# A change to a kernel

A Trainium2 kernel in Tile. Each change is traced through the code before it is run; then its result is given, and at the end why.

## The reference

~~~python
import numpy as np
import jax
import jax.numpy as jnp
def _softmax(x, axis=-1):
    return jax.nn.softmax(x, axis=axis)
def _gelu(x):
    return jax.nn.gelu(x, approximate=True)
def _silu(x):
    return jax.nn.silu(x)
def _sigmoid(x):
    return jax.nn.sigmoid(x)
def _layernorm(x, axis=-1, eps=1e-05):
    m = jnp.mean(x, axis=axis, keepdims=True)
    v = jnp.var(x, axis=axis, keepdims=True)
    return (x - m) / jnp.sqrt(v + eps)
def _scatter_add(tgt, idx, src, axis=0):
    return tgt.at[idx].add(src)
def _segment_sum(src, seg, n):
    return jax.ops.segment_sum(src, seg, n)
kernel_name = 'mk_gnn_preln_d1_gnn_r8_ca77dd'
def setup_inputs(seed: int=0):
    np.random.seed(seed)
    _w = jnp.asarray
    def _rec_inputs():
        import jax
        import jax.numpy as jnp
        _gk = jax.random.key(seed)
        x = -0.000202 + 1 * jax.random.normal(jax.random.fold_in(_gk, 1), (6250, 128), jnp.float32)
        src = jax.random.randint(jax.random.fold_in(_gk, 2), (200000,), 0, 6250, jnp.int32)
        dst = jnp.minimum((6250 * jax.random.uniform(jax.random.fold_in(_gk, 3), (200000,)) ** 2.0).astype(jnp.int32), 49999)
        _o = jnp.argsort(dst, stable=True)
        src = src[_o]
        dst = dst[_o]
        edge_attr_20 = jax.random.uniform(jax.random.fold_in(_gk, 11), (200000, 20), jnp.float32, 0.0, 1)
        edge_weight1 = jax.random.uniform(jax.random.fold_in(_gk, 13), (200000, 1), jnp.float32, 0.0, 1)
        return (x, src, dst, edge_attr_20, edge_weight1)
    x, src, dst, edge_attr_20, edge_weight1 = _rec_inputs()
    def _L0_gnn_setup():
        import jax, jax.numpy as jnp
        import numpy as np
        N_ATOMS = 6250
        N_PAIRS = 200000
        F = 128
        NF = 128
        RBF = 20
        LOG2 = float(np.log(2.0))
        def shifted_softplus(x):
            return jax.nn.softplus(x) - LOG2
        key = jax.random.key(seed)
        ks = jax.random.split(key, 12)
        inv = lambda n: 1.0 / np.sqrt(n)
        return {'atomic_embedding': jax.random.normal(ks[0], (N_ATOMS, F), jnp.float32), 'pair_indices': jax.random.randint(ks[1], (2, N_PAIRS), 0, N_ATOMS, jnp.int32), 'f_ij': jax.random.uniform(ks[2], (N_PAIRS, RBF), jnp.float32), 'f_ij_cutoff': jax.random.uniform(ks[3], (N_PAIRS, 1), jnp.float32), 'W_in': jax.random.normal(ks[4], (F, NF), jnp.float32) * inv(F), 'W_f1': jax.random.normal(ks[5], (RBF, NF), jnp.float32) * inv(RBF), 'b_f1': jnp.zeros((NF,), jnp.float32), 'W_f2': jax.random.normal(ks[6], (NF, NF), jnp.float32) * inv(NF), 'b_f2': jnp.zeros((NF,), jnp.float32), 'W_o1': jax.random.normal(ks[7], (NF, F), jnp.float32) * inv(NF), 'b_o1': jnp.zeros((F,), jnp.float32), 'W_o2': jax.random.normal(ks[8], (F, F), jnp.float32) * inv(F), 'b_o2': jnp.zeros((F,), jnp.float32)}
    _L0_gnn_all = _L0_gnn_setup()
    _L0_gnn_in = {k: v for k, v in _L0_gnn_all.items() if k in ('W_in', 'W_f1', 'b_f1', 'W_f2', 'b_f2', 'W_o1', 'b_o1', 'W_o2', 'b_o2')}
    del _L0_gnn_all
    return {'x': x, 'src': src, 'dst': dst, 'edge_attr_20': edge_attr_20, 'edge_weight1': edge_weight1, 'L0_gnn_W_in': _L0_gnn_in['W_in'], 'L0_gnn_W_f1': _L0_gnn_in['W_f1'], 'L0_gnn_b_f1': _L0_gnn_in['b_f1'], 'L0_gnn_W_f2': _L0_gnn_in['W_f2'], 'L0_gnn_b_f2': _L0_gnn_in['b_f2'], 'L0_gnn_W_o1': _L0_gnn_in['W_o1'], 'L0_gnn_b_o1': _L0_gnn_in['b_o1'], 'L0_gnn_W_o2': _L0_gnn_in['W_o2'], 'L0_gnn_b_o2': _L0_gnn_in['b_o2']}
def reference(x, src, dst, edge_attr_20, edge_weight1, L0_gnn_W_in, L0_gnn_W_f1, L0_gnn_b_f1, L0_gnn_W_f2, L0_gnn_b_f2, L0_gnn_W_o1, L0_gnn_b_o1, L0_gnn_W_o2, L0_gnn_b_o2):
    import jax
    import jax.numpy as jnp
    def _L0_gnn_ref(atomic_embedding, pair_indices, f_ij, f_ij_cutoff, W_in, W_f1, b_f1, W_f2, b_f2, W_o1, b_o1, W_o2, b_o2):
        import jax, jax.numpy as jnp
        import numpy as np
        N_ATOMS = 6250
        N_PAIRS = 200000
        F = 128
        NF = 128
        RBF = 20
        LOG2 = float(np.log(2.0))
        def shifted_softplus(x):
            return jax.nn.softplus(x) - LOG2
        idx_i = pair_indices[0]
        idx_j = pair_indices[1]
        x = atomic_embedding @ W_in
        W_ij = shifted_softplus(f_ij @ W_f1 + b_f1) @ W_f2 + b_f2
        W_ij = W_ij * f_ij_cutoff
        x_ij = x[idx_j] * W_ij
        out = jax.ops.segment_sum(x_ij, idx_i, num_segments=N_ATOMS)
        return shifted_softplus(out @ W_o1 + b_o1) @ W_o2 + b_o2
    edge_index = jnp.stack([src, dst])
    h = jnp.maximum(_layernorm(x, axis=-1), 0.0)
    x = x + _L0_gnn_ref(h, edge_index, edge_attr_20, edge_weight1, L0_gnn_W_in, L0_gnn_W_f1, L0_gnn_b_f1, L0_gnn_W_f2, L0_gnn_b_f2, L0_gnn_W_o1, L0_gnn_b_o1, L0_gnn_W_o2, L0_gnn_b_o2)
    return x
_drawn_inputs = setup_inputs
def setup_inputs(seed=0):
    import zlib
    import numpy as np
    out = dict(_drawn_inputs(seed))
    spreads = {'L0_gnn_b_f1': (0.0, 0.1),
     'L0_gnn_b_f2': (0.0, 0.1),
     'L0_gnn_b_o1': (0.0, 0.1),
     'L0_gnn_b_o2': (0.0, 0.1)}
    factors = {}
    for name, (base, spread) in spreads.items():
        noise = np.random.default_rng([zlib.crc32(name.encode()), seed]).standard_normal(out[name].shape)
        drawn = base * np.exp(spread * noise) if base else spread * noise
        out[name] = jnp.asarray(drawn.astype(out[name].dtype))
    for name, factor in factors.items():
        out[name] = (out[name] * factor).astype(out[name].dtype)
    return out
~~~

## The kernel

This version passes the check below. Parts that the changes do not touch are left out, as marked.

~~~python
from contextlib import ExitStack
import concourse.bass as bass
import concourse.tile as tile
from concourse import mybir
from concourse._compat import with_exitstack
F32 = mybir.dt.float32
BF16 = mybir.dt.bfloat16
I32 = mybir.dt.int32
I16 = mybir.dt.int16
F16 = mybir.dt.float16
AF = mybir.ActivationFunctionType
ALU = mybir.AluOpType
# ... lines 13 to 17 left out
P = 128
SC = 1024
SEG = 512
# ... lines 21 to 23 left out
SLOTS = GRP * CAP + OVC
# ... lines 25 to 27 left out
RND = 8
RKQ = 8
ULAG = 5
AT = {
    "pm": (1, "D2"), "rem1": (2, "DM"), "rem2": (2, "DR"), "ext": (2, "AX"), "p0": (3, "PE2"), "p1": (3, "PE2"),
    "p2": (4, "PE1"), "p3": (4, "PE1"), "o0": (4, "A0"), "o1": (4, "A0"), "o2": (5, "L"), "o3": (5, "A0"),
    "over_pe": (1, "PE1"), "over_out": (1, "PE1"), "over_idx": (5, "DM"), "over_dg": (6, "L"), "over_row": (6, "PE2"),
    "over_eq": (1, "D0"), "over_sum": (8, "PE2"), "over_copy": (1, "A0"), "over_ji": (2, "DM"), "over_int": (3, "AX"),
    "so0": (-3, "D2"), "so1": (-2, "D2"), "so2": (-1, "DR"), "evac": (1, "DM"), "unit": (0, "PE2"), "rk_group": (-6, "DR"),
    "rk_local": (-3, "D2"), "rk_count": (-5, "PE2"), "rk_own": (-4, "D0"), "rk_over": (-2, "PE2"), "rk_slot": (-1, "D1"),
    "stat": (-1, "D2"), "rs0": (0, "AX"), "norm": (0, "D2"), "tp": (1, "PE2"), "relu": (2, "AE"), "mm": (2, "PE1"),
    "x1": (3, "L"), "rm": (3, "D0"), "x2": (3, "A2"), "x3": (4, "D2"), "fmax": (-4, "D2"), "f1": (0, "A1"),
    "f2": (0, "D2"), "f3": (1, "A2"), "f4": (1, "D2"), "l_eq": (1, "DM"), "l_count": (2, "PE2"), "l_dup": (1, "D0"),
    "l_scan": (1, "D0"), "l_before": (1, "PE2"), "l_index": (1, "D0"), "l_id": (2, "DR"), "l_place": (4, "PE2"),
    "l_take": (1, "D0"), "l_dg": (0, "AE"), "l_same": (1, "D0"), "l_sum": (1, "PE2"), "l_copy": (1, "AE"),
    "l_ji": (1, "DM"), "l_int": (4, "L"),
}
UCLASS = 0
LSHIFT = 0
MAGIC = 12582912.0
BIG = 1024
SW = 16
# ... lines 50 to 55 stand in the diff
TAIL_AHEAD = 5
WIN = 21
WSEG = 256
HB = 64
NR = 3 * WIN
NACC = 4
FPARTS = ((0, 3), (3, 2), (5, 1))
CQ = 16
EARLY_N = 256
ZMAX = 60.0
@with_exitstack
def tile_gnn(ctx: ExitStack, tc: tile.TileContext, x, fB, cT, srcT, srcr, srci, dstr, win_, wf1, wf2, bias, bo1c, wo1,
             wo2, consts, ident, cmap, out, n_edges):
    nc = tc.nc
    N = out.shape[0]
    NP = x.shape[0]
    NB, RB, BE = fB.shape
    EP = NB * BE
    KF = 6 * RB
    K1 = KF + 3
    FE = RB * BE // P
    NSC = EP // SC
    HALF = NSC // 2
    spread = big(NSC)
    NCH = -(-n_edges // P)
    NQ = -(-NCH // 4)
    NPT = NP // P
    groups = node_groups(NP)
    tgroups = [(g * 512, min(4, (NP - g * 512) // P)) for g in range(-(-NP // 512))]
    NG = len(groups)
    caps = base_caps(NP, NSC)
# ... lines 87 to 95 stand in the diff
    uslots = unit_slots(rounds)
    units = {i for us in uslots for i in us}
    mbufs = [max(len(qs) + sum(q > qs[-1] and (q + 3 if q + 4 in units else q + 4 + s // 2) <= us[s] for q in mpq) for qs, us in zip(rounds, uslots))
             for s in range(4)]
    splain = [q for q in range(NQ) if q not in mpi]
    plain = {q: n for n, q in enumerate(splain)}
    NS = len(splain)
    LB, LE = listed(NS) if spread else (0, 0)
    CE = min(128, EP // P) if spread else EP // P
    CB = min(4 * NS + 64, EP // P) if spread else 0
    lend = splain[LE - 1] if LE else 0
    scat = [0] * (NQ + 60)
    for q in splain:
# ... lines 109 to 114 stand in the diff
    for q in mpq[1::2] + mpq[-1:] * (len(mpq) % 2):
        scat[q + 10] += 1
    RET = max(120, sum(scat) - 64)
    ret_at = min(i for i in range(len(scat)) if sum(scat[:i + 1]) >= RET)
    cp = ctx.enter_context(tc.tile_pool(name="cp", bufs=1))
    dp = ctx.enter_context(tc.tile_pool(name="dp", bufs=1, space=DRAM))
    pg = ctx.enter_context(tc.tile_pool(name="pg", bufs=2))
    edge = ctx.enter_context(ExitStack())
    ld = edge.enter_context(tc.tile_pool(name="ld", bufs=3))
    wk = edge.enter_context(tc.tile_pool(name="wk", bufs=2))
    sp_ = edge.enter_context(tc.tile_pool(name="sp", bufs=4))
    ps = edge.enter_context(tc.tile_pool(name="ps", bufs=2, space=PSUM))
    accs = []
    for k in range(NACC):
        a_ = dp.tile([ACC_R + LR, P], F32, name=f"acc{k}")
        accs.append(a_)
    tab = dp.tile([NP * 3, P], BF16, name="tab")
    reld = dp.tile([NSC, SC], BF16, name="reld")
    src16 = dp.tile([NSC, SC], I16, name="src16")
    fsd = dp.tile([NB, 3, RB * BE], BF16, name="fsd")
    dropd = dp.tile([P, EP // P], BF16, name="dropd")
    con = cp.tile([P, 16], F32, name="con")
    fmax = cp.tile([P, NB], F32, name="fmax")
    zcol = cp.tile([P, 4], F32, name="zcol")
    loads = {}
    st = {}
    fst = {}
    idt = cp.tile([P, P], F32, name="idt")
    win_sb = cp.tile([P, P], F32, name="win_sb")
    w1f = wk.tile([K1, P], F32, tag="a", name="w1f")
    w2 = cp.tile([P, P], F32, name="w2")
    bf = wk.tile([P, P], F32, tag="dg", name="bf", bufs=1)
    bo2b = cp.tile([P, P], F32, name="bo2b")
    bo1_sb = cp.tile([P, 1], F32, name="bo1_sb")
    nbo1 = cp.tile([P, 1], F32, name="nbo1")
    srcT_sb = cp.tile([P, EP // P], I16, name="srcT_sb")
# ... lines 151 to 157 stand in the diff
    tri = cp.tile([P, P], BF16, name="tri")
    bigi = cp.tile([P, P], BF16, name="bigi")
    iotp = cp.tile([P, SLOTS], F16, name="iotp")
    onesb = cp.tile([P, P], BF16, name="onesb")
    onesf = cp.tile([P, P], F32, name="onesf")
    dropT = cp.tile([P, EP // P], BF16, name="dropT")
    exts = []
    for i in range(2):
        ext_ = cp.tile([P, 4 * RKQ, 3], BF16, name=f"ext{i}")
        exts.append(ext_)
    mos = []
    for i in range(2):
        mo_ = cp.tile([P, PW + 1], BF16, name=f"mo{i}")
        mos.append(mo_)
    rowid = con[:, 0:1]
    wgt = con[:, 1:2]
    wgt2 = con[:, 2:3]
    trash = con[:, 3:4]
    half = con[:, 4:5]
    lane = con[:, 13:14]
    off = con[:, 14:15]
    def zero_piece(eng, k, j, parts=1):
        v = accs[k][:ACC_R].rearrange("(p t) f -> p (t f)", p=P).rearrange("p (r e) -> r p e", r=ZR)
# ... lines 181 to 190 stand in the diff
    def wide(t, T):
        return t.rearrange("p (h t) f -> p h (t f)", t=min(T, 2))
    def nodes(t, o, T):
        return t[:, o:o + T * P].rearrange("f (h p t) -> f h t p", p=P, t=min(T, 2))
    def tiles(t, T):
        return t[:, :T].rearrange("f (h t) p -> f h t p", t=min(T, 2))
    pst = {}
    def xt_load(g):
        o, T = groups[g]
        t_ = ld.tile([P, 2, P], F32, tag="xt", name="xt", bufs=2)
        nc.sync.dma_start(wide(t_[:, :T], T), rows(x, o, T))
        pst["x", g] = t_
    def prep_stat(g):
        o, T = groups[g]
        bn = wk.tile([P, 4, 6], F32, tag="bn", name="bn", bufs=1)
        mv = wk.tile([P, 4, 2], F32, tag="mv", name="mv", bufs=1)
        for t in range(T):
            nc.vector.bn_stats(bn[:, t], pst["x", g][:, t])
        for t in range(T):
            nc.vector.bn_aggr(mv[:, t], bn[:, t])
        var = wk.tile([P, 4], F32, tag="var", name="var", bufs=1)
# ... lines 212 to 273 left out
    def fb_load(b):
        t_ = ld.tile([P, FE], F32, tag="fb", name="fb", bufs=2)
        nc.sync.dma_start(t_, fB[b].rearrange("r e -> (r e)").rearrange("(p e) -> p e", p=P))
        fst[b] = {"f": t_}
# ... lines 278 to 314 left out
    def s1_pe(q):
# ... lines 316 to 319 left out
        st.setdefault(q, {})["z"] = z
    def s1_exp(q):
        a = wk.tile([P, 512], F32, tag="e", name="a", bufs=3)
        nc.scalar.activation(a, st[q]["z"], AF.Exp)
        st[q]["a"] = a
    def s1_ln(q):
        a = st[q]["a"]
        nc.scalar.activation(a, a, AF.Ln, bias=half, scale=0.5)
    def s1_oh(q):
        if q % 2 == 0:
# ... lines 330 to 333 left out
            late["oh"] = oh
        st[q]["oh"] = late["oh"]
    sbs = {}
    def sb_load(k):
        qs = splain[2 * k:2 * k + 2]
        t_ = ld.tile([P, 2 * SEG], I16, tag="sb", name="sb", bufs=4)
        for j, q in enumerate(qs):
            if j and q == qs[0] + 1 and q % 2:
                continue
            n = 2 if j == 0 and len(qs) > 1 and qs[1] == q + 1 and q % 2 == 0 else 1
            o = q % 2 * SEG
            nc.sync.dma_start(t_[:, j * SEG:(j + n) * SEG],
                              src16[q // 2:q // 2 + 1, o:o + n * SEG].to_broadcast([P, n * SEG]))
        sbs[k] = t_
    def plainq(q):
        return q not in mpi and not LB <= plain[q] < LE
    def s1_eq(q):
        if not plainq(q):
            return
        n = plain[q]
        eq = wk.tile([P, 4, P], F32, tag="eq", name="eq", bufs=2)
        v = sbs[n // 2][:, n % 2 * SEG:(n % 2 + 1) * SEG]
        for b in range(2):
            nc.vector.tensor_tensor(eq[:, 2 * b:2 * b + 2],
                                    v[:, 2 * b * P:2 * (b + 1) * P].rearrange("p (i t) -> p t i", t=2),
                                    srcT_sb[:, n * 4 + 2 * b:n * 4 + 2 * b + 2].unsqueeze(2).to_broadcast([P, 2, P]),
                                    op=ALU.is_equal)
# ... lines 361 to 367 stand in the diff
        nc.vector.tensor_tensor(eq, sbs.pop(k).rearrange("p (b i t) -> p b i t", b=4, t=2),
                                srcT_sb[:, n * 4:n * 4 + 8].rearrange("p (b t) -> p b t", t=2).unsqueeze(2)
                                .to_broadcast([P, 4, P, 2]), op=ALU.is_equal)
        lst["eq", k] = eq
    def l_count(g):
        t = ps.tile([P, 512], F32, tag="B", name="lcnt", bufs=4)
        for k in range(2):
            eq = lst.pop(("eq", 2 * g + k))
            for c in range(8):
                nc.tensor.matmul(t[:, 8 * k + c:8 * k + c + 1], eq[:, c // 2, :, c % 2], wgtb, start=True, stop=True)
        lst["cnt", g] = t
    def l_dup(w, g):
        if g == 0:
            lst["dup", w] = sp_.tile([P, 4 * SW], F32, tag="ldup", name="ldup", bufs=2)
        gg = (LB + SW * w) // 4 + g
        nc.vector.tensor_scalar(lst["dup", w][:, 16 * g:16 * g + 16], lst.pop(("cnt", gg))[:, :16], wgt2, None,
                                op0=ALU.is_ge)
    def l_scan(w):
        dup = lst["dup", w]
        j = sp_.tile([P, 4 * SW], F32, tag="lj", name="lj", bufs=1)
        nc.vector.tensor_tensor_scan(j, dup, dup, 0.0, op0=ALU.add, op1=ALU.max)
        jd = sp_.tile([P, 4 * SW], BF16, tag="ljd", name="ljd", bufs=1)
        nc.vector.tensor_tensor(jd, j, dup, op=ALU.mult)
        tot = sp_.tile([P, 1], BF16, tag="ltot", name="ltot", bufs=1)
        nc.vector.tensor_copy(tot, j[:, 4 * SW - 1:])
        lst["j", w], lst["jd", w], lst["tot", w] = j, jd, tot
# ... lines 394 to 397 left out
    def l_index(w):
        n0 = 4 * (LB + SW * w)
        dup, j, pre = lst.pop(("dup", w)), lst.pop(("j", w)), lst.pop(("pre", w))[:, 0:1]
        row = sp_.tile([P, 4 * SW], F32, tag="lrow", name="lrow", bufs=1)
        nc.vector.tensor_scalar(row, j, pre, None, op0=ALU.add)
        oh = sp_.tile([P, P + LCAP + 1], BF16, tag="loh", name="loh", bufs=1)
        nc.vector.tensor_scalar(oh[:, :P + LCAP], iotl, pre, None, op0=ALU.is_equal)
        bad = sp_.tile([P, 4 * SW], F32, tag="lbad", name="lbad", bufs=1)
        nc.vector.tensor_scalar(bad, row, float(P), None, op0=ALU.is_gt)
# ... lines 407 to 411 left out
        ji = sp_.tile([P, 4 * SW], I32, tag="lji", name="lji", bufs=2)
        nc.vector.tensor_tensor(ji, row, srcT_sb[:, n0:n0 + 4 * SW], op=ALU.max)
        nc.vector.tensor_tensor(dropT[:, n0:n0 + 4 * SW], bad, dup, op=ALU.mult)
        lst["ji", w], lst["oh", w] = ji, oh
    def l_id(w):
        n0 = 4 * (LB + SW * w)
        jd = lst.pop(("jd", w))
        own = sp_.tile([P, LCAP], F32, tag="lown", name="lown", bufs=1)
        t = wk.tile([P, 4 * SW], BF16, tag="lsel", name="lsel", bufs=1)
        for k in range(LCAP):
            nc.vector.scalar_tensor_tensor(t, jd, float(k + 1), srcT_sb[:, n0:n0 + 4 * SW], op0=ALU.is_equal,
                                           op1=ALU.mult, accum_out=own[:, k:k + 1])
        two = sp_.tile([P, LCAP, 2], BF16, tag="ltwo", name="ltwo", bufs=1)
# ... lines 425 to 436 left out
    def l_load(j):
        t_ = wk.tile([P, NACC, P], F32, tag="lm", name="lm", bufs=2)
        lst["m", j] = t_
        for k in range(NACC):
            o = l_base(j)
            nc.sync.dma_start(t_[:, k], accs[k][o:o + P, :])
    def l_start(j):
        mp["L", j] = {"so": idl[:, j:j + 1]}
    def l_dg(j):
        dg = wk.tile([P, P], F32, tag="ldg", name="ldg", bufs=1)
        nc.scalar.mul(dg, idt, idl[:, j:j + 1])
        mp["L", j]["dg"] = dg
    def l_same(j):
        eq = wk.tile([P, P], F32, tag="leq", name="leq", bufs=1)
        nc.vector.tensor_scalar(eq, mp["L", j].pop("row")[:, :P], idl[:, j:j + 1], None, op0=ALU.is_equal)
        mp["L", j]["eq"] = eq
    def l_sum(j):
        t = ps.tile([P, 512], F32, tag="B", name="lsum", bufs=4)
        for k in range(NACC):
            nc.tensor.matmul(t[:, :P], mp["L", j]["eq"], lst["m", j][:, k], start=(k == 0), stop=(k == NACC - 1))
# ... lines 457 to 467 stand in the diff
        mp["L", j]["jd"] = jd
    def nchunks(q):
        return min(4, NCH - 4 * q)
    def s2_pe_x(q):
        wn = loads[q // 2][2]
        j = q % 2
        xg = ps.tile([P, 4, P], F32, tag="A", name="xg", bufs=4)
        W = ps.tile([P, 4, P], F32, tag="A", name="W", bufs=4)
        a, b = j * HB, (1 - j) * HB
        nc.tensor.matmul(W.rearrange("p c f -> p (c f)"), onesb[b:b + HB],
                         b2rep[b:b + HB].rearrange("k c f -> k (c f)"), start=True, stop=False)
        for c in range(4):
            nc.tensor.matmul(xg[:, c, :], st[q]["oh"][a:a + NR, c * P:(c + 1) * P], wn[a:a + NR, c // 2, :],
                             start=True, stop=True)
        st[q]["xg"] = xg
        st[q]["W"] = W
    def s2_pe_w(q):
        W = st[q]["W"]
        for c in range(4):
            nc.tensor.matmul(W[:, c, :], st[q]["a"][:, c * P:(c + 1) * P], w2, start=False, stop=(c == 3))
    def s2_copy(q):
        xc = wk.tile([P, 4, P], F32, tag="xc", name="xc")
        for c in range(4):
            nc.scalar.mul(xc[:, c, :], st[q]["xg"][:, c, :], late["c", q // CQ][:, 4 * (q % CQ) + c:4 * (q % CQ) + c + 1])
        st[q]["xc"] = xc
    def s2_m(q):
        if q in mpi:
            m = part_new(q)
# ... lines 496 to 502 stand in the diff
        if not plainq(q):
            return
        m = st[q]["m"]
        st[q]["p"] = []
        for h in range(2):
            pp = ps.tile([P, 2, 256], F32, tag="B", name="pp", bufs=4)
            for c in range(2):
                k = 2 * h + c
                nc.tensor.matmul(pp[:, c, :129], st[q]["eq"][:, k, :], m[:, k, :129], start=True, stop=True)
            st[q]["p"].append(pp)
    def s3_copy(q, h):
# ... lines 514 to 520 stand in the diff
            return
        s = st[q]["s"]
        jf = sp_.tile([P, 4], F32, tag="jf", name="jf")
        g = plain[q] // 4
        if late.get("jg") != g:
            late["jg"] = g
            late["jd"] = sp_.tile([P, 16], F32, tag="jd", name="jd", bufs=2)
            n16 = min(16, 4 * NS - 16 * g)
            nc.vector.tensor_scalar(late["jd"][:, :n16], srcT_sb[:, 16 * g:16 * g + n16], trash, None,
                                    op0=ALU.subtract)
        k = 4 * (plain[q] % 4)
        jd = late["jd"][:, k:k + 4]
        nc.vector.scalar_tensor_tensor(jf, s[:, :, 128], wgt2, jd, op0=ALU.is_lt, op1=ALU.mult)
        st[q]["jf"] = jf
# ... lines 535 to 541 stand in the diff
        if k < K1_END:
            return 0
        if k < K2_END:
            return k % 2
        if k < K3_END:
            return k % 3
        if k < RET:
            return k % 4
        return 1 + k % 3
    sc_n = [0]
    def scatter(s, ji, rows=ACC_R):
        k = acc_of(sc_n[0])
        sc_n[0] += 1
        nc.gpsimd.indirect_dma_start(out=accs[k][:rows, :], out_offset=bass.IndirectOffsetOnAxis(ap=ji, axis=0), in_=s,
                                     in_offset=None, compute_op=ALU.add)
    rk = {}
    mp = {}
    def rank_group(r):
        qs = mpq[RKQ * r:RKQ * r + RKQ]
        nc4 = 4 * len(qs)
        srcf = wk.tile([P, 4 * RKQ], F32, tag="srcf", name="srcf", bufs=1)
        o = 4 * (NS + RKQ * r)
        nc.vector.tensor_scalar(srcf[:, :nc4], srcT_sb[:, o:o + nc4], float(GN // 2), None, op0=ALU.subtract)
# ... lines 565 to 606 left out
    def rank_slot(r):
# ... lines 608 to 620 left out
        o = 4 * (NS + RKQ * r)
# ... lines 622 to 635 left out
    def part_rem(q, k):
# ... lines 637 to 639 left out
        if k == 2:
            del st[q]
# ... lines 642 to 645 left out
        t = ps.tile([P, 512], F32, tag="B", name="pq", bufs=4)
        for c in range(4):
            nc.tensor.matmul(t[:, :PW], mp[q]["pm"][:, c, s * P:(s + 1) * P], high(mp[q]["pt"][:, c:c + 1, :PW])[:, 0],
                             start=(c == 0), stop=(c == 3))
        mp[q]["q", s] = t
    def perm_out(q, s):
        mp[q]["ms", s] = wk.tile([P, MW], BF16, tag=f"ms{s}", name="mst", bufs=mbufs[s])
        nc.scalar.copy(mp[q]["ms", s][:, :PW], mp[q].pop(("q", s))[:, :PW])
    def over_pe(q):
        qs = mpq[mpi[q] // 2 * 2:mpi[q] + 1]
        t = ps.tile([P, 512], F32, tag="B", name="po", bufs=4)
        for c in range(4):
            for h, p in enumerate(qs):
                nc.tensor.matmul(t[h * OVC:(h + 1) * OVC, :PW], mp[p]["pm"][:, c, GRP * CAP:],
                                 high(mp[p]["pt"][:, c:c + 1, :PW])[:, 0], start=(c == 0), stop=(c == 3))
        mp[q]["po"] = t, len(qs) * OVC
    def over_out(q):
        t, n = mp[q].pop("po")
        mo = mos[mpi[q] // 2 % 2]
        nc.scalar.copy(mo[:n, :PW], t[:n, :PW])
        if n < P:
# ... lines 667 to 680 stand in the diff
        t = ps.tile([P, 512], F32, tag="B", name="orow", bufs=4)
        nc.tensor.matmul(t[:, :P], onesf, mp[q]["dg"], start=True, stop=True)
        mp[q]["row"] = t
    def over_eq(q):
        eq = wk.tile([P, P], BF16, tag="oeq", name="oeq", bufs=1)
        nc.vector.tensor_scalar(eq, mp[q].pop("row")[:, :P], mp[q]["so"], None, op0=ALU.is_equal)
        mp[q]["eq"] = eq
    def over_sum(q):
        t = ps.tile([P, 512], F32, tag="B", name="osum", bufs=4)
        mo = mos[mpi[q] // 2 % 2]
        nc.tensor.matmul(t[:, :P + 4], mp[q]["eq"], mo[:, 2 * P:], start=True, stop=False)
        nc.tensor.matmul(t[:, :P], mp[q]["eq"], mo[:, P:2 * P], start=False, stop=False)
# ... lines 693 to 706 stand in the diff
        scatter(mp[q]["os"][:, :P], mp[q]["ji"][:, 0:1])
    def unit_oh(r, s, h):
        qs = rounds[r]
        for q in qs[h * len(qs) // 3:(h + 1) * len(qs) // 3]:
            so = wk.tile([P, GN], BF16, tag="so", name="so", bufs=RND + 1)
            w = mp[q]["ms", s].bitcast(F32)
            nc.vector.tensor_scalar(so, iotw[:, :GN], w[:, 3 * P // 2:3 * P // 2 + 1], None, op0=ALU.is_equal)
            mp[q]["oh"] = so
    un = {}
    def unit_pe(r, s):
        ts = []
        for g in range(4):
            t = ps.tile([P, 512], F32, tag="B", name="un", bufs=4)
            ts.append(t)
        qs = rounds[r]
        for q in qs:
            for k in range(3):
                for g in range(4):
                    v = slice(g * CAP, (g + 1) * CAP)
                    nc.tensor.matmul(ts[g][:, :GN], mp[q]["ms", s][v, k * P:(k + 1) * P], mp[q]["oh"][v],
                                     start=(q == qs[0] and k == 0), stop=(q == qs[-1] and k == 2))
        un[r, s] = ts
    def unit_evac(r, s):
        for g, t in enumerate(un.pop((r, s))):
            o = (4 * s + g) * GN
            v = accT[:, o:o + GN]
# ... lines 733 to 736 left out
    def s3_scatter(q):
        if q in mpi:
            return
        if plainq(q):
            for c in range(nchunks(q)):
                scatter(st[q]["s"][:, c, :P], st[q]["ji"][:, c:c + 1])
        else:
            w, k = divmod(plain[q] - LB, SW)
            for c in range(nchunks(q)):
                scatter(st[q]["m"][:, c, :P], lst["ji", w][:, 4 * k + c:4 * k + c + 1], l_base(w) + P)
        del st[q]
    idx = {}
    late = {}
    def load_idx(s, lo, hi, tag, **kw):
        dst_sb = pg.tile([HALF, hi - lo], I32, tag=tag, name="dst_sb", **kw)
        nc.sync.dma_start(dst_sb, dstr[s * HALF:(s + 1) * HALF, lo:hi])
        src_i = pg.tile([HALF, hi - lo], I32, tag=tag, name="src_i", **kw)
        nc.sync.dma_start(src_i, srci[s * HALF:(s + 1) * HALF, lo:hi])
        idx[s, lo] = (dst_sb, src_i)
    def c_load(b):
        n = min(4 * CQ, EP // P - 4 * CQ * b)
        t_ = ld.tile([P, 4 * CQ], F32, tag="cb", name="cb", bufs=2)
        nc.sync.dma_start(t_[:, :n], cT[:, 4 * CQ * b:4 * CQ * b + n])
        late["c", b] = t_
# ... lines 761 to 769 stand in the diff
        nc.sync.dma_start(src16[s * HALF:(s + 1) * HALF, lo:hi], s16)
    with tc.manual_schedule():
        nc.scalar.preload_act_table_set("natural_log_exp_and_others")
        nc.gpsimd.memset(zero, 0.0)
        nc.gpsimd.iota(iotw, pattern=[[1, GN // 2 + SLOTS]], base=-(GN // 2), channel_multiplier=0, allow_small_or_imprecise_dtypes=True)
        fts = []
        for i in range(3):
            ft_ = cp.tile([P, SC], BF16, name=f"ft{i}")
            fts.append(ft_)
            nc.gpsimd.memset(ft_[96:P, :], 1.0)
        for j in range(ZR):
            zero_piece(nc.gpsimd, 0, j)
        xt_load(0)
        nc.scalar.dma_start(con, consts)
        fb_load(0)
        nc.scalar.dma_start(idt, ident)
        load_idx(0, 0, SC, "pm")
        nc.sync.dma_start(win_sb, win_)
        nc.sync.dma_start(w1f, wf1)
        for a, b in ((0, CE), (4 * NS, CB)) if CB > CE else ((0, CE),):
            src_cols(a, b)
            src_narrow(a, b, nc.gpsimd)
# ... lines 792 to 796 left out
        base_i = cp.tile([HALF, 2, SC // WSEG], I32, name="base_i")
        ext = cp.tile([HALF, 6], F32, name="ext")
        onesc = cp.tile([P, 1], F32, name="onesc")
# ... lines 800 to 845 left out
        ws = cp.tile([K1, P], BF16, name="ws")
        split3(ws, w1f, K1, 7, "w1")
        load_sc(0)
        b2p = cp.tile([P, P], BF16, name="b2p")
        split3(b2p, bf, P, 10, "b2")
        b2rep = cp.tile([P, 4, P], BF16, name="b2rep")
        nc.gpsimd.tensor_copy(b2rep, b2p.unsqueeze(1).to_broadcast([P, 4, P]))
        for j in range(ZR):
# ... lines 854 to 864 left out
        for i in range(2):
            m_ = cp.tile([P, 4, 132], F32, name=f"m{i}")
            nc.vector.tensor_copy(m_[:, :, 128:129], wgt.unsqueeze(1).to_broadcast([P, 4, 1]))
            ms.append(m_)
        for mo_ in mos:
            nc.vector.tensor_copy(mo_[:, PW:PW + 1], wgt)
        idl = cp.tile([P, max(NW, 1)], F32, name="idl")
        iotl = cp.tile([P, P + LCAP], F16, name="iotl")
        nc.vector.tensor_scalar(iotl, iotw[:, GN // 2:GN // 2 + P + LCAP], float(LCAP - 1), None, op0=ALU.subtract)
        sb_load(0)
        if NQ > 2:
            load_sc(1)
        if NB > 1:
            fb_load(1)
        hooks = {}
        def at(i, point, fn, *a):
            hooks.setdefault((i, point), []).append((fn, a))
        def put(name, base, fn, *a, busy=()):
            d, point = AT[name]
            i = max(clear(base + d, busy) if busy else base + d, 0)
            at(i, point, fn, *a)
            return i
        def run(i, point):
            for fn, a in hooks.pop((i, point), []):
                fn(*a)
# ... lines 890 to 898 stand in the diff
            t_ = pg.tile([HALF, 2, SEG], I32, tag="pm", name="half")
            v = slice(k * SEG, (k + 1) * SEG)
            nc.sync.dma_start(t_[:, 0], dstr[HALF:2 * HALF, v])
            nc.sync.dma_start(t_[:, 1], srci[HALF:2 * HALF, v])
            idx[1, k * SEG] = (t_[:, 0], t_[:, 1])
        def half_piece(k):
            lo, hi = k * SEG, (k + 1) * SEG
            r = rel(1, lo, hi, "x3", bufs=1)
            src_cast(1, lo, hi, nc.vector, "h", bufs=1)
            rel_ext(1 + k, r)
        for k in range(2):
            at(k + 1 if spread else 0, "L", half_load, k)
            at(2 * k + 3 if spread else 0, "D2", half_piece, k)
        for j in range(ZR):
            at(Z2[j] if spread else 0, "L", zero_piece, nc.sync, 2, j)
        for j in range(ZR):
            at(Z3[j] if spread else 0, "L", zero_piece, nc.sync, 3, j)
        for g in range(1, NG):
            if not spread:
                xt_load(g)
                for fn in (prep_stat, prep_rs0, prep_norm, prep_tp, prep_relu, prep_mm, prep_x1, prep_rm, prep_x2,
# ... lines 920 to 923 left out
            at(t0 - 3, "L", xt_load, g)
# ... lines 925 to 934 left out
        for b in range(1, NB):
            t0 = 2
            if b > 1:
# ... lines 938 to 940 left out
                at(max(0, t0 - 6), "L", fb_load, b)
            if b > 1:
                put("fmax", t0, fb_max, b)
            else:
                at(1, "D2", fb_max, b)
# ... lines 946 to 956 left out
        def late_bias():
# ... lines 958 to 962 left out
            late["bps"] = bps
        def late_add():
            nc.vector.tensor_tensor(bo2b, bo2b, late["bps"][:, 0], op=ALU.add)
        def bound_abs():
            t_ = wk.tile([K1, P], F32, tag="h", name="wabs", bufs=1)
            nc.scalar.activation(t_, w1f, AF.Abs)
            v_ = wk.tile([K1, P], F32, tag="rm", name="wsel", bufs=1)
            nc.vector.tensor_copy(v_, con[:K1, 15:16].to_broadcast([K1, P]))
            late["wabs"] = t_, v_
        def bound_sum():
            t_ = ps.tile([P, 512], F32, tag="B", name="gps", bufs=4)
            nc.tensor.matmul(t_[:, :P], late["wabs"][1], late["wabs"][0], start=True, stop=True)
            late["gps"] = t_
        def bound_max():
            nc.vector.tensor_reduce(zcol[:, 0:1], late["gps"][:, :P], axis=AX.X, op=ALU.max)
# ... lines 978 to 981 left out
        def large_any():
            t_ = ps.tile([P, 512], F32, tag="B", name="lps", bufs=4)
            nc.tensor.matmul(t_[:, 0:1], onesf, zcol[:, 2:3], start=True, stop=True)
            late["lps"] = t_
        def large_all():
            nc.vector.tensor_scalar(zcol[:, 3:4], late["lps"][:, 0:1], 0.0, None, op0=ALU.is_gt)
        def r0_load(g):
            o, T = tgroups[g]
            t_ = ld.tile([P, 4, P], F32, tag="fb", name="r0t", bufs=2)
            nc.sync.dma_start(wide(t_[:, :T], T), rows(accs[0], o, T))
            pst["r", g] = t_
# ... lines 993 to 998 left out
        def r0_add(g):
            o, T = tgroups[g]
            v = nodes(accT, o, T)
            nc.vector.tensor_tensor(v, tiles(pst["p", g], T), v, op=ALU.add)
        def x_load(k):
            tag, n = (("pt", 3), ("pt", 3), ("pm", 2), ("pm", 2))[k]
            t_ = pg.tile([P, PW, 4] if tag == "pt" else [P, 4, SLOTS // 2], F32, tag=tag, name="xl")
            v = t_.rearrange("p a b -> p (a b)")
# ... lines 1007 to 1019 left out
        if spread:
            k = clear(mid + 9, busy, 2)
            at(k - 1, "D2", bound_abs)
# ... lines 1023 to 1025 left out
            at(k - 1, "D2", large_own)
# ... lines 1027 to 1033 left out
        at(mid, "L", late_loads)
# ... lines 1035 to 1037 left out
        for k in range(4):
            at(mpq[-1] + 7 + k, "L", x_load, k)
        for g in range(10, len(tgroups)):
            at(max(NQ + 1, mpq[-1] + 11), "L", x_last, g)
        for g in range(len(tgroups)):
            at(mpq[-1] + (10 if g < 10 else 7) + g, "D2", x_bias, g)
        r0_at = 0
        for g in range(len(tgroups)):
            i = clear(max(r0_at + 1, ret_at + 5), units)
            r0_at = i
            at(i - 2, "L", r0_load, g)
            at(i, "PE2", r0_tp, g)
            at(i + 1, "D0", r0_add, g)
        for r in range(-(-len(mpq) // RKQ)):
            i = mpq[RKQ * r]
            early = i < 8
            i = max(i, 6)
            put("rk_group", i, rank_group, r)
            put("rk_local", i, rank_local, r)
            k = put("rk_count", i, rank_count, r, busy=units)
            k = max(k + 1, i + AT["rk_own"][0])
            at(k, AT["rk_own"][1], rank_own, r)
            k = clear(max(k, i + AT["rk_over"][0]), units)
            at(k, AT["rk_over"][1], rank_over, r)
            k = max(k + 1, i + AT["rk_slot"][0])
            assert k <= i + 1
# ... lines 1064 to 1070 stand in the diff
                i = splain[n] + 2 if w else 6 + 2 * g
                while w and (i not in mpi or i in units):
                    i -= 1
                for k in range(2):
                    kk = (LB + SW * w + 4 * g) // 2 + k
                    at(max(0, i + k - 2), "L", sb_load, kk)
                    put("l_eq", i + k, l_eq, kk)
                i = put("l_count", i, l_count, (LB + SW * w) // 4 + g, busy=units)
                k = put("l_dup", i, l_dup, w, g)
            i = put("l_scan", i, l_scan, w)
            i = put("l_before", i - 1, l_before, w, busy=units)
            put("l_index", i, l_index, w)
            assert i + 1 <= splain[LB + SW * w] + 1
            put("l_id", i, l_id, w)
            i = put("l_place", i, l_place, w, busy=units)
            put("l_take", i, l_take, w)
            i = clear(wend[w] + 12, units)
            at(i, "L", l_start, w)
            put("l_dg", i, l_dg, w)
            at(i, "PE2", over_row, ("L", w))
            put("l_same", i, l_same, w)
            k = clear(i + AT["l_sum"][0], units)
            at(k - 1, "L", l_load, w)
            at(k, AT["l_sum"][1], l_sum, w)
            put("l_copy", k, l_copy, w)
            put("l_ji", k, l_ji, w)
            k = put("l_int", k, over_int, ("L", w))
# ... lines 1098 to 1105 stand in the diff
            put("rem2", q, part_rem, q, 2)
            put("ext", q, part_ext, q)
            if q + 4 in units:
                for s in range(4):
                    at(q + 3, "PE2", permute, q, s)
                for s in range(4):
                    at(q + 3, "PE2", perm_out, q, s)
            else:
                for s in range(4):
                    put(f"p{s}", q, permute, q, s)
                    put(f"o{s}", q, perm_out, q, s)
            if mpi[q] % 2 or q == mpq[-1]:
                k = mpq[mpi[q] + 1] if mpi[q] + 1 < len(mpq) else q + 2
                put("over_pe", k, over_pe, q)
                put("over_out", k, over_out, q)
                put("over_idx", q, over_idx, q)
                put("over_dg", q, over_dg, q)
                k = put("over_row", q, over_row, q, busy=units)
                put("over_eq", k, over_eq, q)
                k = put("over_sum", q, over_sum, q, busy=units)
                put("over_copy", k, over_copy, q)
# ... lines 1127 to 1130 left out
        for r, us in enumerate(uslots):
            for s, k in enumerate(us):
                for h in range(3):
                    d, point = AT[f"so{h}"]
# ... lines 1135 to 1142 left out
        for i in range(max(NQ + 7, last + 22, r0_end + 2, lend + 24)):
            if i % 2 == 0 and i // 2 + 2 <= (NQ - 1) // 2:
                load_sc(i // 2 + 2)
            run(i, "L")
# ... lines 1147 to 1189 left out
            run(i, "D2")
# ... lines 1191 to 1197 left out
    dmax = cp.tile([P, 1], F32, name="dmax")
    nc.vector.tensor_reduce(dmax, dropT, axis=AX.X, op=ALU.max)
    flagf = cp.tile([HALF, 6], F32, name="flagf")
# ... lines 1201 to 1205 left out
    flag1 = cp.tile([1, 1], F32, name="flag1")
    nc.vector.tensor_reduce(flag1, fps[:, 0:7], axis=AX.X, op=ALU.max)
    nc.vector.tensor_tensor(flag1, flag1, zcol[0:1, 3:4], op=ALU.max)
    flagi = cp.tile([1, 3], I32, name="flagi")
# ... lines 1210 to 1213 left out
    with tc.For_i(0, redo, 1):
        anew = nc.values_load(flagi[:, 1:2], min_val=0, max_val=1, skip_runtime_bounds_check_because="0 or 1")
        with tc.For_i(0, anew, 1):
            nc.vector.memset(accT, 0.0)
            for k in range(1, NACC):
                for j in range(ZR):
# ... lines 1220 to 1222 left out
        with tc.For_i(0, trips, 1) as ci:
            dcol = wk.tile([P, 1], I32, bufs=1, tag="dcol", name="dcol")
# ... lines 1225 to 1227 left out
            scol = wk.tile([P, 1], I32, bufs=1, tag="scol", name="scol")
# ... lines 1229 to 1232 left out
            cm = wk.tile([1, 1], I32, bufs=1, tag="cm", name="cm")
            nc.sync.dma_start(cm, cmap[0:1, bass.ds(ci, 1)])
            _, (cr,) = nc.values_load_multi_w_load_instructions(
                cm, engines=[SP], min_val=0, max_val=EP // P - 1,
                skip_runtime_bounds_check_because="a column of the table")
            nc.sync.dma_start(xcol, dropd[:, bass.ds(cr, 1)])
            sb = wk.tile([P, P], I32, bufs=1, tag="oeq", name="fsb")
# ... lines 1240 to 1283 left out
            ji = wk.tile([P, 1], I32, bufs=1, tag="fji", name="fji")
            nc.vector.tensor_scalar(ji, dlt[:, 1:2], trash, None, op0=ALU.add)
            nc.gpsimd.indirect_dma_start(out=accs[1][:, :], out_offset=bass.IndirectOffsetOnAxis(ap=ji[:, 0:1], axis=0),
                                         in_=s, in_offset=None, compute_op=ALU.add)
    edge.close()
    la = ctx.enter_context(tc.tile_pool(name="la", bufs=TAIL_AHEAD + 2))
    tk = ctx.enter_context(tc.tile_pool(name="tk", bufs=3))
    pt = ctx.enter_context(tc.tile_pool(name="pt", bufs=2, space=PSUM))
    with tc.manual_schedule():
        tl = {}
        TG = len(tgroups)
        def t_load(g, k):
            o, T = tgroups[g]
            t_ = la.tile([P, 4, P], F32, tag=f"a{k}", name="ta_in")
            nc.sync.dma_start(wide(t_[:, :T], T), rows(accs[k], o, T))
            tl.setdefault(g, {})[k] = t_
# ... lines 1300 to 1303 left out
        def t_sum2(g):
            T = tgroups[g][1]
            a1 = tl[g][1]
            eng = nc.vector if g % 2 else nc.gpsimd
            eng.tensor_tensor(a1[:, :T], a1[:, :T], tl[g][2][:, :T], op=ALU.add)
# ... lines 1309 to 1313 left out
        def t_cp(g):
            o, T = tgroups[g]
            oT = tk.tile([P, 4, P], F32, tag="oT", name="oT")
            nc.vector.tensor_tensor(tiles(oT, T), tiles(tl[g]["tp"], T), nodes(accT, o, T), op=ALU.add)
# ... lines 1318 to 1441 left out
def _layout(inputs):
# ... lines 1443 to 1486 left out
    return {
# ... lines 1488 to 1492 left out
        "srci": srcp.reshape(-1, 2, P).transpose(0, 2, 1).reshape(-1, SC),
# ... lines 1494 to 1521 left out
~~~

## The check

Each version is built for the chip and then run in the instruction-level simulator with its race detector on. The run must end, and the outputs must be finite and agree with the reference within bounds. A version can fail by a data race, a semaphore race, a deadlock, NaN or inf, wrong values, a read of memory that it has not written, or a refusal by the build. The simulator fills memory that was never written with NaN and refuses most reads of bytes that still belong to an earlier tile. Tile gives a tile its slot at its first write; tiles of one tag take their slots in the order in which the code first writes them, while other ready work may be reordered; a deadlock over slots is found when the kernel is built.

## Change 1, to the kernel above

~~~diff
--- before.py
+++ after.py
@@ -50,6 +50,8 @@
 LEARLY = 8
 LLATE = 12
 LCAP = 7
+LFIRST = 3
+LREST = 36
 PW = 387
 MW = 388
 PREP_GAP = 9
@@ -87,9 +89,8 @@
     ACC_R = NP + P
     GN = NP // GRP
     ZR = 10 if ACC_R % 10 == 0 else 1
-    ZL = 3
-    K1_END, K2_END, K3_END = 2, 8, 140
-    Z2, Z3 = [0, 0, 1, 1, 2, 2, 3, 3, 4, 4], range(13, 43, 3)
+    K1_END, K2_END, K3_END = 2, 24, 170
+    Z2, Z3 = [0, 1, 1, 2, 2, 3, 3, 4, 4, 5], range(18, 58, 4)
     mpq = sorted_quads(NQ)
     mpi = {q: n for n, q in enumerate(mpq)}
     rounds = unit_rounds(mpq)
@@ -109,6 +110,7 @@
         scat[q + (2 if LB <= plain[q] < LE else 4)] += min(4, NCH - 4 * q)
     NW = (LE - LB) // SW
     LR = P * NW
+    NA = min(LFIRST, NW)
     wend = [splain[LB + SW * (w + 1) - 1] for w in range(NW)]
     for w in range(NW):
         scat[wend[w] + 16] += 1
@@ -151,7 +153,7 @@
     wo1_sb = cp.tile([P, P], F32, name="wo1_sb")
     wo2_sb = cp.tile([P, P], F32, name="wo2_sb")
     accT = cp.tile([P, NP], F32, name="accT")
-    zero = accT[:, NP - ACC_R // ZR:]
+    zero = cp.tile([P, ACC_R // ZR], F32, name="zero")
     wgtb = cp.tile([P, 1], BF16, name="wgtb")
     iotw = cp.tile([P, GN // 2 + SLOTS], F16, name="iot")
     iot = iotw[:, GN // 2:]
@@ -181,10 +183,9 @@
         w = ACC_R // ZR // parts
         for h in range(parts):
             eng.dma_start(v[j][:, h * w:(h + 1) * w], zero[:, :w])
-    def zero_list(k, j):
-        v = accs[k][ACC_R:].rearrange("(p t) f -> p (t f)", p=P)
-        a, b = j * LR // ZL, (j + 1) * LR // ZL
-        nc.sync.dma_start(v[:, a:b], zero[:, :b - a])
+    def zero_list(k, a, b):
+        v = accs[k][ACC_R + P * a:ACC_R + P * b].rearrange("(p t) f -> p (t f)", p=P)
+        nc.sync.dma_start(v, zero[:, :(b - a) * P])
     def rows(t, o, T):
         n = min(T, 2)
         return t[o:o + T * P, :].rearrange("(h p t) f -> p h (t f)", p=P, t=n)
@@ -361,7 +362,7 @@
         st[q]["eq"] = eq
     lst = {}
     def l_base(w):
-        return ACC_R + P * (NW - 1 - w)
+        return ACC_R + P * (NA - 1 - w if w < NA else NA + NW - 1 - w)
     def l_eq(k):
         n = 2 * k
         eq = wk.tile([P, 4, P, 2], BF16, tag="eql", name="eql", bufs=4)
@@ -457,11 +458,11 @@
         nc.tensor.matmul(t[:, P:P + 1], mp["L", j]["eq"], wgt, start=True, stop=True)
         mp["L", j]["sum"] = t
     def l_copy(j):
-        s = sp_.tile([P, 132], F32, tag="os", name="os", bufs=4)
+        s = sp_.tile([P, 132], F32, tag="os", name="os", bufs=6)
         nc.scalar.copy(s[:, :P + 1], mp["L", j].pop("sum")[:, :P + 1])
         mp["L", j]["os"] = s
     def l_ji(j):
-        jd = sp_.tile([P, 2], F32, tag="ojd", name="ojd", bufs=3)
+        jd = sp_.tile([P, 2], F32, tag="ojd", name="ojd", bufs=5)
         nc.vector.tensor_scalar(jd[:, 0:1], idl[:, j:j + 1], trash, None, op0=ALU.subtract)
         nc.vector.scalar_tensor_tensor(jd[:, 1:2], mp["L", j]["os"][:, P:P + 1], wgt2, jd[:, 0:1], op0=ALU.is_lt,
                                        op1=ALU.mult)
@@ -496,7 +497,7 @@
         elif plainq(q):
             m = ms[plain[q] % 2]
         else:
-            m = sp_.tile([P, 4, 132], F32, tag="s", name="s")
+            m = sp_.tile([P, 4, 132], F32, tag="s", name="s", bufs=6)
         nc.vector.tensor_tensor(m[:, :, :P], st[q]["W"], st[q]["xc"], op=ALU.mult)
         st[q]["m"] = m
     def s3_pe(q):
@@ -514,7 +515,7 @@
         if not plainq(q):
             return
         if h == 0:
-            st[q]["s"] = sp_.tile([P, 4, 132], F32, tag="s", name="s")
+            st[q]["s"] = sp_.tile([P, 4, 132], F32, tag="s", name="s", bufs=6)
         nc.scalar.copy(st[q]["s"][:, 2 * h:2 * h + 2, :129], st[q]["p"][h][:, :, :129])
     def s3_idx(q):
         if not plainq(q):
@@ -535,7 +536,7 @@
     def s3_ji(q):
         if not plainq(q):
             return
-        ji = sp_.tile([P, 4], I32, tag="ji", name="ji")
+        ji = sp_.tile([P, 4], I32, tag="ji", name="ji", bufs=6)
         nc.scalar.activation(ji, st[q]["jf"], AF.Identity, bias=trash)
         st[q]["ji"] = ji
     def acc_of(k):
@@ -667,14 +668,14 @@
             nc.vector.memset(mo[n:, :PW], 0.0)
     def over_idx(q):
         mo = mos[mpi[q] // 2 % 2]
-        so = sp_.tile([P, 1], F32, tag="ovs", name="ovs", bufs=3)
+        so = sp_.tile([P, 1], F32, tag="ovs", name="ovs", bufs=5)
         nc.vector.scalar_tensor_tensor(so, mo[:, PW - 1:PW], float(GN), mo[:, PW - 2:PW - 1], op0=ALU.mult, op1=ALU.add)
         mp[q]["so"] = so
     def over_dg(q):
         dg = wk.tile([P, P], F32, tag="dg", name="dg", bufs=1)
         nc.scalar.mul(dg, idt, mp[q]["so"])
         mp[q]["dg"] = dg
-        jd = sp_.tile([P, 2], F32, tag="ojd", name="ojd", bufs=3)
+        jd = sp_.tile([P, 2], F32, tag="ojd", name="ojd", bufs=5)
         nc.scalar.activation(jd[:, 0:1], mp[q]["so"], AF.Identity, bias=off)
         mp[q]["jd"] = jd
     def over_row(q):
@@ -693,14 +694,14 @@
         nc.tensor.matmul(t[:, :P], mp[q]["eq"], mo[:, :P], start=False, stop=True)
         mp[q]["sum"] = t
     def over_copy(q):
-        s = sp_.tile([P, 132], F32, tag="os", name="os", bufs=4)
+        s = sp_.tile([P, 132], F32, tag="os", name="os", bufs=6)
         nc.scalar.copy(s[:, :P + 4], mp[q].pop("sum")[:, :P + 4])
         mp[q]["os"] = s
     def over_ji(q):
         s, jd = mp[q]["os"], mp[q]["jd"]
         nc.vector.scalar_tensor_tensor(jd[:, 1:2], s[:, P + 3:P + 4], wgt2, jd[:, 0:1], op0=ALU.is_lt, op1=ALU.mult)
     def over_int(q):
-        ji = sp_.tile([P, 1], I32, tag="oji", name="oji", bufs=2)
+        ji = sp_.tile([P, 1], I32, tag="oji", name="oji", bufs=5)
         nc.scalar.activation(ji, mp[q]["jd"][:, 1:2], AF.Identity, bias=trash)
         mp[q]["ji"] = ji
     def over_scatter(q):
@@ -761,9 +762,9 @@
     def src_cols(a, b):
         t_ = wk.tile([P, b - a], I32, tag="lm", name="srci", bufs=2)
         nc.sync.dma_start(t_, srcT[:, a:b])
-        late["srci"] = t_
+        late["srci", a] = t_
     def src_narrow(a, b, eng):
-        eng.tensor_copy(srcT_sb[:, a:b], late["srci"])
+        eng.tensor_copy(srcT_sb[:, a:b], late["srci", a])
     def src_cast(s, lo, hi, eng, tag, pool=wk, **kw):
         s16 = pool.tile([HALF, hi - lo], I16, tag=tag, name="s16", **kw)
         eng.tensor_copy(s16, idx[s, lo][1])
@@ -890,9 +891,9 @@
         at(1 if spread else 0, "D2", rel_ext, 0, rel0)
         if CE < EP // P:
             w = (CE + 4 * NS) // 2
-            for i, a, b in ((9, CE, w), (11, w, 4 * NS), (13, CB, EP // P)):
+            for i, a, b in ((8, CE, w), (10, w, 4 * NS), (13, CB, EP // P)):
                 at(i, "L", src_cols, a, b)
-                at(i + 1, "D2", src_narrow, a, b, nc.vector)
+                at(i + 4, "D2", src_narrow, a, b, nc.vector)
         for b in range(1, -(-NQ // CQ)):
             at(CQ * b - CQ // 2, "L", c_load, b)
         def half_load(k):
@@ -1064,7 +1065,7 @@
             at(k, AT["rk_slot"][1], rank_slot, r)
         for k in range(1, -(-NS // 2)):
             if not LB <= 2 * k < LE:
-                at(max(0, splain[2 * k] - 2), "L", sb_load, k)
+                at(max(0, splain[2 * k] - 4), "L", sb_load, k)
         for w in range((LE - LB) // SW):
             for g in range(4):
                 n = LB + SW * (w - 1) + 4 * g - LSHIFT
@@ -1098,8 +1099,9 @@
             at(k, "S", over_scatter, ("L", w))
         if LE:
             for k in range(NACC):
-                for j in range(ZL):
-                    at((0, 3, 6, 9)[k] + j + 1, "L", zero_list, k, j)
+                at((5, 6, 7, 8)[k], "L", zero_list, k, 0, NA)
+                for j in range(NA, NW, 4):
+                    at(LREST + k + j, "L", zero_list, k, j, min(j + 4, NW))
         for q in mpq:
             put("pm", q, perm_oh, q)
             put("rem1", q, part_rem, q, 1)
~~~

### Trace

1. Hunks in order.
   - New constants `LFIRST = 3`, `LREST = 36`.
   - `K2_END`, `K3_END` become 24 and 170. `Z2` runs over 0..5 and `Z3` over 18..54 in steps of 4. `ZL` goes.
   - `NA = min(3, NW)`.
   - `zero` becomes its own `cp` tile instead of a slice of `accT`.
   - `zero_list(k, a, b)` clears list blocks a..b of acc k, and `l_base` is remapped.
   - In pool `sp`: `s` 4→6, `os` 4→6, `ojd` 3→5, `ji` 4→6, `ovs` 3→5, `oji` 2→5.
   - `late["srci"]` is keyed by `a`. Column loads move to 8, 10, 13, narrowed at +4.
   - `sb_load` of plain pairs moves from -2 to -4.
   - `zero_list` is issued at 5..8 for blocks 0..NA, and at `LREST + k + j` for the rest.

2. Who writes `zero` before its first read? `nc.gpsimd.memset(zero, 0.0)` stands before the first `zero_piece(nc.gpsimd, 0, j)` and covers the whole tile. The widest read is `zero[:, :w]` with w = ACC_R // ZR. NP is set by left-out lines; if it is 6272, ACC_R = 6400, ZR = 10 and the width is 640. `zero_list` reads at most 4*128 = 512 columns. In the redo path `nc.vector.memset(accT, 0.0)` used to clear the slice as well. The new tile is never written again, so it still holds zeros there. Nothing stale is read.

3. Does any part of `accT` lose its first write? Units write 4 groups of GN for each of 4 values of s, which is 16*GN. The memset covered only a tail, so the other columns never relied on it. The body of `unit_evac` is left out, but it treats all groups alike.

4. Shapes in `zero_list`. The destination is P*(b-a) rows as "(p t) f -> p (t f)", so t = b-a and the width is 128*(b-a). The source is `zero[:, :(b - a) * P]`. For a=0, b=3 both are 384; for a full later group both are 512. The last group is cut by `min(j + 4, NW)` on both sides. Shapes agree.

5. Is `l_base` one-to-one? w=0,1,2 give blocks 2,1,0. w=3 gives NA+NW-1-3 = NW-1, and w=NW-1 gives NA = 3. All of 0..NW-1 is hit once, inside `LR = P * NW`. `l_load` and the scatter bound both call `l_base`. The index arithmetic in `l_index` is partly left out; no printed line hard-codes the old formula.

6. Could a scatter into a list come before its clear and be wiped?
   - First lists: clears stand at 5, 6, 7, 8. For w=0 the last count is at 12+2 = 14, dup at 15, scan at 16, and `assert i + 1 <= splain[LB + SW * w] + 1` gives splain[LB] ≥ 16. The list scatter comes about two slots later, near 18, so every clear is earlier.
   - Later lists: w=3 uses block NW-1, the last one cleared. Its scatters start after splain[LB+48]+2, where splain[LB] ≥ 16 gives at least 16+48+2 = 66. Even NW = 24 has its last clear at 36+3+23 = 62. The rest follow later.

7. Do the late clears touch rows in use? At 36 and on, w=0..2 scatters name `accs[k][:l_base(w) + P]`, at most ACC_R+3P rows. The clears start at ACC_R+3P. These are disjoint, so neither loses data.

8. New overlap: a scatter of w=3 names all rows up to NW blocks, including block 0, which `l_load(2)` reads. `l_load(2)` stands near wend[2]+13, after the first w=3 scatters, so the sync queue must wait for scatters already written. Is that a cycle? Those scatters need `m` tiles and `lst["ji", 3]`, whose loads stand earlier in the sync queue. They do not need `l_load(2)` or anything behind it. It costs time only. The data agree too, since w=3 writes its own block or ordinary rows.

9. Main rows against clears. acc 2 is first hit at k=26 (24%3=0, 25%3=1, 26%3=2). Plain scatters begin at slot 4 with four each, so k=26 cannot come before slot 10, while `Z2` ends at slot 5. acc 3 is first hit at k=171. `Z3` ends at 54. If every quad were plain, 171 would fall near slot 46, before 54. However, permuted quads are mixed in, and with about half of them plain it falls near slot 90. The old pair (140, 40) fitted just as loosely. `sorted_quads` is left out, so the density is not proved. Since splain[LB] ≥ 16 and CE=128 suggests a small LB, a low density is likely.

10. Column loads. Tag `lm` has 2 slots. Loads at 8 and 10 take both; the load at 13 needs the slot that the narrowing at 12 frees. Narrowing is at 12, 14, 17, and the first `l_load` comes after wend[0]+12 ≥ 43. Each `late["srci", a]` is written under the key that `src_narrow` reads, the prologue pair (0 and 4*NS) included. Readers: columns from 128 serve n ≥ 32, which plain work reaches at slot 32 or later. List w=1 reaches them at slot ≥ 26, less a small step back. The third range serves rank group 2, at mpq[16]-6. With a half density that is about 26, against 17. Only a dense early `mpq` would break it, and that list is left out.

11. `sb` slots: 4. List tiles are loaded at 4, 5, 6, ... and read three slots later, so four of them overlap the plain tiles. Assume splain is about 0, 2, 4...: k=2 is loaded at 4 and k=3 at 8. The load of k=3 then waits for `l_eq` of slot 8, and the next list load for that of slot 9. Those compares need only loads already ahead in the sync queue. The stall delays `load_sc` (four slots ahead) and `xt_load` (two ahead of `prep_stat`) by one or two slots. The columns loaded at 8 are now narrowed at 12, so Vector does not need them behind the stall. No cycle appears under this assumed spacing.

12. Deeper rings only loosen waits. Both sites of `s`, `os` and `ojd` carry the same new count. Indirect scatters read `s` and `ji` at six deep, while `jf` stays at four and is read by the activation at once.

13. Space. Growth is 2560 for `zero`, 2*2112 for `s`, 2*528 for `os` and a few hundred bytes for the small tags, about 8 KiB. The Trainium skill gives about 208 KiB usable per partition. Many tiles are left out, so the total cannot be formed.

14. No fault was found on printed lines. The riskiest new access is the w=3 scatter into the last block, closed by the clear at `LREST + k + j` standing before splain[LB+48]+2. What remains is space, the `Z3` order and the slot spacing of `sb`. The forecast is a pass.

Verdict before the run: it passes the check (chance of passing: 75 in 100).

### Result

The version passed the check. It also gave the right result on a Trainium2 chip.

## Why change 1 passed

A near version gave wrong values:

~~~text
output 0 (6250, 128): relative error 6.392e-02 (under 2e-2 is asked for); farthest at (0, 56): -16.481307983398438 for -1.0791274309158325
~~~

From that version to this one:

~~~diff
--- before.py
+++ after.py
@@ -154,5 +154,5 @@
     wo2_sb = cp.tile([P, P], F32, name="wo2_sb")
     accT = cp.tile([P, NP], F32, name="accT")
-    zero = accT[:, NP - ACC_R // ZR:]
+    zero = cp.tile([P, ACC_R // ZR], F32, name="zero")
     wgtb = cp.tile([P, 1], BF16, name="wgtb")
     iotw = cp.tile([P, GN // 2 + SLOTS], F16, name="iot")
~~~

The change moves clears later. The last `Z3` entry goes from 40 to 54, and list blocks from `NA` on are cleared at `LREST + k + j`, so not before slot 36. Each clear copies from `zero`, so that source must still hold zeros then.

`zero = cp.tile([P, ACC_R // ZR], F32, name="zero")` ensures this. The printed lines write it once, by `nc.gpsimd.memset(zero, 0.0)`. The old source, `accT[:, NP - ACC_R // ZR:]`, is the tail of the tile that `unit_evac` addresses at `o = (4 * s + g) * GN`. The highest `s` lands in that tail.

The near version differs only in this line. Its wrong values, -16.48 for -1.08 at (0, 56), fit late clears that copy partial sums from `accT` into acc 3 or the list rows, which are later added to the result. The message does not name the clear, so which one is likely only. Ordering an access after an earlier write does not help: the read then faithfully gets the new contents. The rule comes from the code's dataflow. Before the change the same slice passed with `Z3` ending at 40 and list clears by slot 12, presumably ahead of the first evacuation into the tail; the unit slots are left out.

The trace in hindsight. Step 2 comes nearest: "The new tile is never written again". It applies this only to the redo path and never asks whether the late clears could still have used the `accT` tail; step 3 asks about the first write of `accT` instead. Step 14 names another access as riskiest.

False numbers. Step 6: "scan at 16"; `l_scan` is based on the count's slot 14, giving 15, so the assert gives `splain[LB]` ≥ 15, and its 66 becomes 65. Step 10: "≥ 43" becomes 42, and "≥ 26" becomes 25. All margins survive.

Steps 9, 10, 11 and 13 rested on left-out lists or guessed spacing. The pass settles their doubts about order, slots and space for this input.

To carry over. When a change moves zero-fills later and their source is a slice of a buffer used for results, compare the last fill with the first result write into that slice; a source tile written once removes the question.
